# A change to a kernel

A Trainium2 kernel in raw Bass. Each change is traced through the code before it is run; then its result is given, and at the end why.

## The inputs

From the reference program:

~~~python
kernel_name = 'mk_gnn_resnorm_d1_gnn_r8_f7e9a5'
_drawn_inputs = setup_inputs
def setup_inputs(seed: int=0):
    np.random.seed(seed)
    _w = jnp.asarray
    def _rec_inputs():
        import jax
        import jax.numpy as jnp
        _gk = jax.random.key(seed)
        x = -0.000202 + 1 * jax.random.normal(jax.random.fold_in(_gk, 1), (12500, 64), jnp.float32)
        src = jax.random.randint(jax.random.fold_in(_gk, 2), (400000,), 0, 12500, jnp.int32)
        dst = jax.random.randint(jax.random.fold_in(_gk, 3), (400000,), 0, 12500, jnp.int32)
        _o = jnp.argsort(dst, stable=True)
        src = src[_o]
        dst = dst[_o]
        edge_attr_64 = -8.16379e-05 + 0.999858 * jax.random.normal(jax.random.fold_in(_gk, 12), (400000, 64), jnp.float32)
        edge_weight1 = jax.random.uniform(jax.random.fold_in(_gk, 13), (400000, 1), jnp.float32, 0.0, 0.999999)
        return (x, src, dst, edge_attr_64, edge_weight1)
    x, src, dst, edge_attr_64, edge_weight1 = _rec_inputs()
    def _L0_gnn_setup():
        import jax, jax.numpy as jnp
        import numpy as np
        N_SRC = 12500
        N_DST = 12500
        N_EDGES = 200000
        HID = 64
        key = jax.random.key(seed)
        ks = jax.random.split(key, 7)
        feat_src = jax.random.normal(ks[0], (N_SRC, HID), dtype=jnp.float32)
        review_feat = jax.random.normal(ks[1], (N_EDGES, HID), dtype=jnp.float32)
        edge_w = jax.random.uniform(ks[2], (N_EDGES, 1), dtype=jnp.float32)
        bound = float(np.sqrt(6.0 / (HID + HID)))
        node_w = jax.random.uniform(ks[3], (HID, HID), dtype=jnp.float32, minval=-bound, maxval=bound)
        review_w = jax.random.uniform(ks[4], (HID, HID), dtype=jnp.float32, minval=-bound, maxval=bound)
        src_idx = jax.random.randint(ks[5], (N_EDGES,), 0, N_SRC, dtype=jnp.int32)
        dst_idx = jax.random.randint(ks[6], (N_EDGES,), 0, N_DST, dtype=jnp.int32)
        return {'feat_src': feat_src, 'review_feat': review_feat, 'edge_w': edge_w, 'node_w': node_w, 'review_w': review_w, 'src_idx': src_idx, 'dst_idx': dst_idx}
    _L0_gnn_all = _L0_gnn_setup()
    _L0_gnn_in = {k: v for k, v in _L0_gnn_all.items() if k in ('node_w', 'review_w')}
    del _L0_gnn_all
    return {'x': x, 'src': src, 'dst': dst, 'edge_attr_64': edge_attr_64, 'edge_weight1': edge_weight1, 'L0_gnn_node_w': _L0_gnn_in['node_w'], 'L0_gnn_review_w': _L0_gnn_in['review_w']}
def setup_inputs(seed=0):
    import zlib
    import numpy as np
    out = dict(_drawn_inputs(seed))
    spreads = {}
    factors = {}
    for name, (base, spread) in spreads.items():
        noise = np.random.default_rng([zlib.crc32(name.encode()), seed]).standard_normal(out[name].shape)
        drawn = base * np.exp(spread * noise) if base else spread * noise
        out[name] = jnp.asarray(drawn.astype(out[name].dtype))
    for name, factor in factors.items():
        out[name] = (out[name] * factor).astype(out[name].dtype)
    return out
~~~

## The kernel

This version passes the check below. Parts that the changes do not touch are left out, as marked.

~~~python
from collections import namedtuple
from contextlib import ExitStack
import concourse.bass as bass
from concourse import mybir
ALU = mybir.AluOpType
ACT = mybir.ActivationFunctionType
F32 = mybir.dt.float32
F16 = mybir.dt.float16
BF16 = mybir.dt.bfloat16
I32 = mybir.dt.int32
U32 = mybir.dt.uint32
AX_X = mybir.AxisListType.X
P = 128
LO_BITS = 7
TILES = 25
CHUNK_SLOTS = 2
PARTS = 5
PART_BUFS = 3
WIN = 128
WIN_SHIFT = 7
GT = 18
HOT_BUFS = 3
SPAN = 7
UT = 16
SLOTS = 4
BATCH = 4
CYCLE = 16
UNITS = 116
STEPS = (2, 1, 2, 1, 2, 2, 1, 2, 1, 2)
LATE_UNITS = 4
PAD = 32
BEGUN = 2
FAR = -1000.0
LN_EPS = 1e-5
def build(nc, x, src, dst, attr, weight, node_w, review_w, out):
    NODES, F = x.shape
    EDGES = src.shape[0]
    CHUNK = P * TILES
    ALL_CHUNKS = EDGES // CHUNK
    GROUP = GT * P
    UNIT = UT * P
    COUNTED_FROM = UNITS * UNIT
    COUNTED = (EDGES - COUNTED_FROM) // P
    GROUPS = (COUNTED - 1) // GT + 1
    GT0 = COUNTED - (GROUPS - 1) * GT
    PER_PART = TILES // PARTS
    NS = GT * SPAN
    HI = (NODES - 1) // P + 1
    HALF = HI * SPAN // 2
    ROUND_GROUPS = len(STEPS)
    ROUNDS = (GROUPS - 1) // ROUND_GROUPS - 1
    BT = BATCH * UT
    BATCHES = UNITS // BATCH
    QUADS = P // PAD
    BLOCKS_U = UT // QUADS
    assert EDGES == ALL_CHUNKS * CHUNK and 2 * F == P
    assert sum(STEPS) == CYCLE and CYCLE == 4 * BATCH and SLOTS == BATCH and UNITS % BATCH == 0
    assert GROUPS - 1 == (ROUNDS + 1) * ROUND_GROUPS and UNITS == (ROUNDS + 1) * CYCLE + LATE_UNITS
    assert GT0 >= HOT_BUFS and GT % HOT_BUFS == 0 and UNITS <= P and GROUPS <= P
    assert TILES == PARTS * PER_PART and WIN == 1 << WIN_SHIFT and P == 1 << LO_BITS
    assert HI % 2 == 0 and HALF <= 512 and HI * SPAN <= 2048 and NS <= P and ALL_CHUNKS <= P
    MAX_WINDOWS = (NODES - 1) // WIN + 1
    ALL_WINDOWS = MAX_WINDOWS * ALL_CHUNKS
    late_rows = range(((UNITS - LATE_UNITS) * UNIT * NODES // EDGES - WIN) // P,
                      (UNITS * UNIT * NODES // EDGES + 2 * WIN) // P + 1)
    LATE_NODES = (late_rows[0] * P, (late_rows[-1] + 1) * P)
    J = 8
    middle = late_rows[len(late_rows) // 2]
    edges = sorted({*range(0, late_rows[0], J), late_rows[0], middle, *range(late_rows[-1] + 1, HI, J), HI})
    blocks = [(h, until - h) for h, until in zip(edges, edges[1:])]
    BLOCKS = len(blocks)
    late = [b for b, (h, _) in enumerate(blocks) if h in late_rows]
    early = [b for b in range(BLOCKS) if b not in late]
    ACT_BLOCKS = len(early) // 2 + 1
    assert late_rows[-1] + 1 < NODES // P and late_rows[0] > 0
    BY_P = NODES // P
    G_DST_DMAS = 1 + (GT - 1) // GT0 + 1
    with ExitStack() as ctx:
        def sb(name, shape, dt=F32):
            return ctx.enter_context(nc.sbuf_tensor(name, shape, dt))
        def ps(name, shape, dt=F32):
            return ctx.enter_context(nc.psum_tensor(name, shape, dt))
        def sem(name):
            return ctx.enter_context(nc.semaphore(name))
        sums = sb("sums", [P, NODES + WIN])
        rows = sb("rows", [P, SLOTS, UT, 2 * F])
        stage = [sb(f"stage{b}", [BT, 2, P], I32) for b in range(2)]
        stage_w = [sb(f"stage_w{b}", [BT, P]) for b in range(2)]
        unit_src = sb("unit_src", [BT, P])
        unit_rel = sb("unit_rel", [BT, P])
        unit_first = sb("unit_first", [BT, 1])
        first_at = sb("first_at", [BT, 2, BATCH * BLOCKS_U])
        first_mask = sb("first_mask", [BT, 2, BATCH * BLOCKS_U])
        quad_of = sb("quad_of", [BT, P])
        all_ones = sb("all_ones", [BT, P])
        part_i = sb("part_i", [P, 2], I32)
        part_f = sb("part_f", [P, 3])
        src_cols = sb("src_cols", [P, BATCH, BT], I32)
        rel_cols = sb("rel_cols", [P, BATCH, 2, BT])
        slot_dst = sb("slot_dst", [P, BATCH, BATCH * BLOCKS_U])
        unit_hot = [sb(f"unit_hot{b}", [P, UT, PAD]) for b in range(2)]
        slot_hot = [sb(f"slot_hot{b}", [P, BLOCKS_U, WIN]) for b in range(2)]
        unit_slots = [sb(f"unit_slots{b}", [P, BLOCKS_U * 2 * F]) for b in range(2)]
        x_tab = sb("x_tab", [P, HI, F])
        counts = sb("counts", [P, HI, NS])
        g_idx = sb("g_idx", [GT, 2, P], I32)
        g_w = sb("g_w", [GT, P])
        g_attr = sb("g_attr", [P, GT, F])
        hi_lo = sb("hi_lo", [GT, 2, P], I32)
        tile_first = sb("tile_first", [GT, 1])
        w_cut = sb("w_cut", [GT, 2, P], BF16)
        KEY, LO, REL, W1, W2, W0 = range(6)
        packed = sb("packed", [GT, W0, P])
        cols = sb("cols", [P, W0 + 1, GT])
        slot_rel = sb("slot_rel", [NS, 1])
        slot_no = sb("slot_no", [NS, 1])
        spread = sb("spread", [GT, NS])
        hot_key = [sb(f"hot_key{b}", [P, HI * SPAN], BF16) for b in range(HOT_BUFS)]
        hot_lo = [sb(f"hot_lo{b}", [P, 3, P], BF16) for b in range(HOT_BUFS)]
        hot_rel = sb("hot_rel", [P, GT, SPAN])
        x_sums = sb("x_sums", [P, NS])
        attr_sums = sb("attr_sums", [P, NS])
        fold = sb("fold", [P, F])
        slot_rows = sb("slot_rows", [NS, 2 * F])
        slot_scatter = sb("slot_scatter", [NS, WIN])
        column = sb("column", [P, WIN])
        count16 = sb("count16", [P, HI * SPAN], F16)
        ident = sb("ident", [P, P])
        eps = sb("eps", [P, 1])
        group_tab = sb("group_tab", [1, GROUPS], I32)
        unit_tab = sb("unit_tab", [1, UNITS], I32)
        flag_tab = sb("flag_tab", [1, 2], I32)
        room = counts[:, :, :].rearrange("p h n -> p (h n)")
        def part(at, np_, shape, dt=F32):
            size = 1
            for n in shape:
                size *= n
            flat = room[0:np_, at:at + size]
            flat = flat.bitcast(dt) if dt != F32 else flat
            return at + size, flat.rearrange("p (a b) -> p a b", a=shape[0])
        at, g_dst = part(0, GROUPS, [GT, P], I32)
        at, g_lo_hi = part(at, GROUPS, [2, GT])
        at, g_wide = part(at, GROUPS, [2, GT])
        at, g_bad = part(at, GROUPS, [1, 8])
        at, u_dst = part(at, UNITS, [UT, P], I32)
        at, u_lo_hi = part(at, UNITS, [2, UT])
        at, u_wide = part(at, UNITS, [2, UT])
        at, u_bad = part(at, UNITS, [1, 8])
        at, u_last = part(at, UNITS, [1, 1])
        at, slot_far = part(at, NS, [2, GT])
        at, bad_row = part(at, 1, [1, GROUPS + UNITS])
        at, u_rows = part(at, 1, [2, UNITS])
        at, g_worst = part(at, 1, [1, 2])
        at, calm = part(at, 1, [4, LATE_UNITS])
# ... lines 155 to 157 left out
        at, dst_i = part(0, ALL_CHUNKS, [1, CHUNK], I32)
        at, ones = part(at, P, [1, P])
        at, lo_diag = part(at, ALL_CHUNKS, [1, ALL_CHUNKS])
        at, lo_hi_col = part(at, ALL_CHUNKS, [1, 2])
        at, lo_hi_row = part(at, 1, [2, ALL_CHUNKS])
        at, windows_i = part(at, 1, [2, ALL_CHUNKS], I32)
        at, windows_f = part(at, 1, [2, ALL_CHUNKS])
        at, lo_all = part(at, P, [1, ALL_CHUNKS])
        at, base_tab = part(at, 1, [1, ALL_CHUNKS], I32)
        at, window_tab = part(at, 1, [1, ALL_CHUNKS + 1], I32)
        at, src_sb = part(at, P, [CHUNK_SLOTS, TILES], I32)
        at, dst_sb = part(at, P, [CHUNK_SLOTS, TILES], I32)
        at, w_sb = part(at, P, [CHUNK_SLOTS, TILES])
        at, dst_left = part(at, P, [1, TILES])
        at, scatter = part(at, P, [PART_BUFS, PER_PART * WIN])
# ... lines 173 to 189 left out
        unit_window_ps = turn_ps[:, 384:384 + WIN]
        batch_ps = attr_ps[:, P:P + 3 * BT]
        first_ps = attr_ps[:, P + 3 * BT:P + 3 * BT + BATCH * BLOCKS_U]
        window_ps = unit_ps
        REL_COL = (W0 + 1) * GT
# ... lines 195 to 212 left out
        batch_read = sem("batch_read")
        attr_landed = [sem(f"attr_landed{s}") for s in range(SLOTS)]
        gathers_begun = sem("gathers_begun")
        gathered = [sem(f"gathered{s}") for s in range(SLOTS)]
        unit_hot_made = sem("unit_hot_made")
        slot_hot_made = sem("slot_hot_made")
# ... lines 219 to 242 left out
        hot_ready = sem("hot_ready")
        counted = sem("counted")
        counts_read = sem("counts_read")
        attr_read = sem("attr_read")
# ... lines 247 to 265 left out
        def by_partition(dram, c):
            return dram[bass.ds(c * CHUNK, CHUNK)].rearrange("(p k) -> p k", k=TILES)
        def tiles_of(g):
            return GT0 if isinstance(g, int) and g == 0 else GT
        def edges_of(g):
            if isinstance(g, int) and g == 0:
                return bass.ds(COUNTED_FROM, GT0 * P)
            return bass.ds(COUNTED_FROM + GT0 * P + (g - 1) * GROUP, GROUP)
        def tiles_before(g):
            return 0 if isinstance(g, int) and g == 0 else (g - 1) * GT + GT0
        weights = weight.rearrange("e a -> (e a)")
        def is_narrow(eng):
            return eng.value_load(flag_tab[0:1, 0:1], min_val=0, max_val=1)
        def is_calm(eng):
            return eng.value_load(flag_tab[0:1, 1:2], min_val=0, max_val=1)
        Unit = namedtuple("Unit", "u i b")
        Batch = namedtuple("Batch", "q buf stage k")
        Step = namedtuple("Step", "g units batch added")
        def unit_at(r, i):
            return Unit(r * CYCLE + i, i % CYCLE, r * BATCH + i // BATCH)
        def batch_at(r, c):
            return Batch(r * BATCH + c, c % BATCH, c % 2, r * (BATCH // 2) + c // 2)
        def round_steps(r):
            i, adds = 0, r * (CYCLE + ROUND_GROUPS) + 1
            for n, size in enumerate(STEPS):
                units = [unit_at(r, k) for k in range(i, i + size)]
                begun = [k // BATCH for k in range(i, i + size) if k % BATCH == 0]
                batch = batch_at(r, begun[0] + 2) if begun else None
                if isinstance(r, int) and batch and batch.q >= BATCHES:
                    batch = None
                yield Step(r * ROUND_GROUPS + n + 1, units, batch, adds)
                i += size
                adds += size + 1
        last_units = [unit_at(ROUNDS + 1, i) for i in range(LATE_UNITS)]
        last_adds = (ROUNDS + 1) * (CYCLE + ROUND_GROUPS) + 1
        def each_unit(eng, do):
            with eng.Fori(0, ROUNDS + 1) as r:
                for i in range(CYCLE):
                    do(unit_at(r, i))
            for unit in last_units:
                do(unit)
        def at_chunk_slot(c):
            return c, c % CHUNK_SLOTS, c // CHUNK_SLOTS
        def each_chunk(eng, do):
            with eng.Fori(0, ALL_CHUNKS // CHUNK_SLOTS) as r:
                for s in range(CHUNK_SLOTS):
                    do(r * CHUNK_SLOTS + s, s, r)
            assert ALL_CHUNKS % CHUNK_SLOTS == 1
            return do(*at_chunk_slot(ALL_CHUNKS - 1))
        @block.sync
        def _(sp):
            def load_batch(batch):
                if not isinstance(batch.q, int) or batch.q >= 2:
                    sp.wait_ge(batch_turned, batch.q - 1)
                edges = bass.ds(batch.q * (BT * P), BT * P)
                for n, dram in enumerate((src, dst)):
                    sp.dma_start(stage[batch.stage][:, n, :], dram[edges].rearrange("(t e) -> t e", e=P)
                                 ).then_inc(batch_landed[batch.stage], 16)
                sp.dma_start(stage_w[batch.stage][:, :], weights[edges].rearrange("(t e) -> t e", e=P)
                             ).then_inc(batch_landed[batch.stage], 16)
            def load_attr(unit):
                s = unit.i % SLOTS
                if not isinstance(unit.u, int) or unit.u >= SLOTS:
                    sp.wait_ge(unit_summed, unit.u - SLOTS + 1 + BEGUN)
                sp.dma_start(rows[:, s, :, F:2 * F],
                             attr[bass.ds(unit.u * UNIT, UNIT), :].rearrange("(t e) f -> e t f", e=P)
                             ).then_inc(attr_landed[s], 16)
            def load_unit(unit):
                if unit.i % BATCH == 0:
                    c = unit.i // BATCH
                    batch = Batch(unit.b + 1, (c + 1) % BATCH, (c + 1) % 2, None)
                    if not isinstance(unit.b, int) or 2 <= batch.q < BATCHES:
                        load_batch(batch)
                load_attr(unit)
            def load_chunk(c, s, r):
                sp.wait_ge(slot_free[s], r + 1)
                sp.dma_start(src_sb[:, s, :], by_partition(src, c)).then_inc(src_landed[s], 16)
                sp.dma_start(dst_sb[:, s, :], by_partition(dst, c)).then_inc(edge_landed[s], 16)
                sp.dma_start(w_sb[:, s, :], by_partition(weights, c)).then_inc(edge_landed[s], 16)
                sp.dma_start(chunk_rows[:, s, :, F:2 * F],
                             attr[bass.ds(c * CHUNK, CHUNK), :].rearrange("(p k) f -> p k f", k=TILES)
                             ).then_inc(edge_landed[s], 16)
            for c in range(2):
                load_batch(batch_at(0, c))
            sp.dma_start(u_dst, dst[0:COUNTED_FROM].rearrange("(u t e) -> u t e", t=UT, e=P)).then_inc(u_dst_loaded, 16)
            sp.dma_start(g_dst[1:GROUPS, :, :], dst[COUNTED_FROM + GT0 * P:EDGES].rearrange(
                "(g t e) -> g t e", t=GT, e=P)).then_inc(g_dst_loaded, 16)
            for t0 in range(0, GT, GT0):
                n = min(GT0, GT - t0)
                sp.dma_start(g_dst[0:1, t0:t0 + n, :], dst[COUNTED_FROM:COUNTED_FROM + n * P].rearrange(
                    "(a t e) -> a t e", a=1, e=P)).then_inc(g_dst_loaded, 16)
            sp.dma_start(w_both[:, 0:F], node_w).then_inc(w_loaded, 16)
            sp.dma_start(w_both[:, F:2 * F], review_w).then_inc(w_loaded, 16)
            for i in range(SLOTS):
                load_attr(unit_at(0, i))
            sp.wait_ge(tables_ready, 1)
            with sp.If(is_narrow(sp) == 1):
                for i in range(SLOTS, CYCLE):
                    load_unit(unit_at(0, i))
                with sp.Fori(1, ROUNDS + 1) as r:
                    for i in range(CYCLE):
                        load_unit(unit_at(r, i))
                for unit in last_units:
                    load_unit(unit)
            with sp.Else():
                for s in range(SLOTS):
                    sp.wait_ge(attr_landed[s], 16)
                    sp.wait_ge(gathered[s], 16 * UT)
                sp.dma_start(dst_i[:, 0, :], dst.rearrange("(c e) -> c e", e=CHUNK)).then_inc(chunk_dst_loaded, 16)
                each_chunk(sp, load_chunk)
            for n, b in enumerate(early + late):
                h0, j = blocks[b]
                if n < ACT_BLOCKS:
                    sp.wait_ge(act_scaled, n + 1)
                else:
                    sp.wait_ge(pool_scaled, n - ACT_BLOCKS + 1)
                whole = min(j, BY_P - h0)
                if whole:
                    sp.dma_start(out[h0 * P:(h0 + whole) * P, :].rearrange("(h l) f -> l h f", l=P),
                                 x_tab[:, h0:h0 + whole, :]).then_inc(stored, 16)
                if whole < j:
                    sp.dma_start(out[BY_P * P:NODES, :], x_tab[0:NODES - BY_P * P, BY_P, :]).then_inc(stored, 16)
            sp.wait_ge(stored, 16 * (sum(h0 < BY_P for h0, _ in blocks) + (BY_P < HI)))
        @block.gpsimd
        def _(pool):
            def gather_unit(unit):
                s, c = unit.i % SLOTS, unit.i // BATCH
                pool.wait_ge(src_ready, unit.b + 1)
                if not isinstance(unit.u, int) or unit.u >= SLOTS:
                    pool.wait_ge(unit_summed, unit.u - SLOTS + 1 + BEGUN)
                pool.sem_inc(gathers_begun, 1)
                for t in range(UT):
                    k = unit.i % BATCH * UT + t
                    pool.indirect_dma_start(
                        out=rows[:, s, t, 0:F], out_offset=None, in_=x,
                        in_offset=bass.IndirectOffsetOnAxis(ap=src_cols[:, c, k:k + 1].bitcast(U32), axis=0),
                    ).then_inc(gathered[s], 16)
            def gather_chunk(c, s, r):
                pool.wait_ge(src_landed[s], (r + 1) * 16)
                pool.wait_ge(slot_free[s], r + 1)
                pool.sem_inc(gathers_begun, 1)
                for k in range(TILES):
                    pool.indirect_dma_start(
                        out=chunk_rows[:, s, k, 0:F], out_offset=None, in_=x,
                        in_offset=bass.IndirectOffsetOnAxis(ap=src_sb[:, s, k:k + 1].bitcast(U32), axis=0),
                    ).then_inc(chunk_gathered[s][k // PER_PART], 16)
            pool.memset(ident[:, :], 0.0).then_inc(masks_made, 1)
            pool.memset(first_mask[:, 0, :], 1.0).then_inc(masks_made, 1)
            pool.memset(first_mask[:, 1, :], 0.0).then_inc(masks_made, 1)
            pool.iota(quad_of[:, :], pattern=[[1, QUADS], [0, PAD]], base=0, channel_multiplier=0,
                      allow_small_or_imprecise_dtypes=True).then_inc(masks_made, 1)
            pool.iota(part_i[:, 0:1], pattern=[[0, 1]], base=0, channel_multiplier=1).then_inc(masks_made, 1)
            pool.iota(column[:, :], pattern=[[1, WIN]], base=0, channel_multiplier=0,
                      allow_small_or_imprecise_dtypes=True).then_inc(masks_made, 1)
            pool.wait_ge(masks_made, 6)
            pool.affine_select(out=ident[:, :], in_=ident[:, :], compare_op=ALU.not_equal, fill=1.0,
                               base=0, pattern=[[-1, P]], channel_multiplier=1).then_inc(masks_made, 1)
            pool.affine_select(out=first_mask[:, 0, :], in_=first_mask[:, 0, :], compare_op=ALU.is_ge, fill=0.0,
                               base=0, pattern=[[-QUADS, BATCH * BLOCKS_U]], channel_multiplier=1
                               ).then_inc(masks_made, 1)
            pool.affine_select(out=first_mask[:, 1, :].rearrange("p (u b) -> p u b", u=BATCH),
                               in_=first_mask[:, 1, :].rearrange("p (u b) -> p u b", u=BATCH),
                               compare_op=ALU.not_equal, fill=-1.0,
                               base=0, pattern=[[-UT, BATCH], [0, BLOCKS_U]], channel_multiplier=1
                               ).then_inc(masks_made, 1)
            pool.wait_ge(masks_made, 9)
            pool.affine_select(out=first_mask[:, 0, :], in_=first_mask[:, 0, :], compare_op=ALU.is_ge, fill=0.0,
                               base=QUADS - 1, pattern=[[QUADS, BATCH * BLOCKS_U]], channel_multiplier=-1
                               ).then_inc(masks_made, 1)
            pool.memset(spread[:, :], 1.0).then_inc(pool_made, 1)
            pool.memset(fold[:, :], 0.0).then_inc(pool_made, 1)
            pool.iota(count16[:, :], pattern=[[1, HI * SPAN]], base=0, channel_multiplier=0,
                      allow_small_or_imprecise_dtypes=True).then_inc(pool_made, 1)
            pool.iota(slot_far[:, 0, :], pattern=[[-SPAN, GT]], base=0, channel_multiplier=1,
                      allow_small_or_imprecise_dtypes=True).then_inc(pool_made, 1)
            pool.wait_ge(pool_made, 4)
            pool.affine_select(out=fold[:, :], in_=fold[:, :], compare_op=ALU.not_equal, fill=1.0,
                               base=0, pattern=[[-1, F]], channel_multiplier=1).then_inc(pool_made, 1)
            pool.affine_select(out=spread[:, :], in_=spread[:, :], compare_op=ALU.is_ge, fill=0.0,
                               base=0, pattern=[[1, NS]], channel_multiplier=-SPAN).then_inc(pool_made, 1)
            pool.wait_ge(pool_made, 6)
            pool.affine_select(out=fold[:, :], in_=fold[:, :], compare_op=ALU.not_equal, fill=1.0,
                               base=-F, pattern=[[-1, F]], channel_multiplier=1).then_inc(pool_made, 1)
            pool.affine_select(out=spread[:, :], in_=spread[:, :], compare_op=ALU.is_ge, fill=0.0,
                               base=SPAN - 1, pattern=[[-1, NS]], channel_multiplier=SPAN).then_inc(pool_made, 1)
            for i in range(SLOTS):
                gather_unit(unit_at(0, i))
            pool.wait_ge(tables_ready, 1)
            with pool.If(is_narrow(pool) == 1):
                for i in range(SLOTS, CYCLE):
                    gather_unit(unit_at(0, i))
                with pool.Fori(1, ROUNDS + 1) as r:
                    for i in range(CYCLE):
                        gather_unit(unit_at(r, i))
                for unit in last_units:
                    gather_unit(unit)
            with pool.Else():
                for s in range(SLOTS):
                    pool.wait_ge(attr_landed[s], 16)
                    pool.wait_ge(gathered[s], 16 * UT)
                each_chunk(pool, gather_chunk)
            for n, b in enumerate((early + late)[ACT_BLOCKS:]):
                h0, j = blocks[b]
                y = x_tab[:, h0:h0 + j, :]
                pool.wait_ge(rstd_ready, ACT_BLOCKS + n + 1)
                pool.tensor_tensor(y, y, rstd[:, h0:h0 + j].unsqueeze(2).to_broadcast([P, j, F]), ALU.mult
                                   ).then_inc(pool_scaled, 1)
        @block.vector
        def _(dve):
            steps = 0
            def step(ins):
                nonlocal steps
                steps += 1
                ins.then_inc(dve_step, 1)
                dve.wait_ge(dve_step, steps)
            def prepare_batch(batch):
                dve.wait_ge(batch_landed[batch.stage], (batch.k + 1) * 48)
                if not isinstance(batch.q, int) or batch.q >= 1:
                    dve.wait_ge(batch_turned, batch.q)
                src_i, dst_i = stage[batch.stage][:, 0, :], stage[batch.stage][:, 1, :]
                dve.tensor_reduce(unit_first[:, :], dst_i, AX_X, ALU.min).then_inc(batch_step, 1)
                dve.tensor_copy(unit_src[:, :], src_i)
                dve.wait_ge(batch_step, batch.q + 1)
                dve.tensor_scalar(unit_rel[:, :], dst_i, unit_first[:, 0:1], None, ALU.subtract)
                dve.tensor_scalar(first_at[:, :, :], first_mask[:, :, :], unit_first[:, 0:1], None, ALU.mult
                                  ).then_inc(batch_prepared, 1)
            def take_src(batch):
                dve.wait_ge(batch_read, batch.q + 1)
                dve.tensor_copy(src_cols[:, batch.buf, :], batch_ps[:, 0:BT]).then_inc(src_ready, 1)
            def make_unit_hot(unit):
                h, k = unit.i % 2, unit.i % BATCH * UT
                dve.wait_ge(batch_read, unit.b + 1)
                dve.wait_ge(unit_summed, unit.u - 1 + BEGUN)
                hot = unit_hot[h][:, :, 0:SPAN]
                rel, w = (rel_cols[:, unit.i // BATCH, n, k:k + UT].unsqueeze(2).to_broadcast([P, UT, SPAN])
                          for n in range(2))
                dve.tensor_tensor(hot, column[:, 0:SPAN].unsqueeze(1).to_broadcast([P, UT, SPAN]), rel, ALU.is_equal
                                  ).then_inc(unit_hot_made, 1)
                dve.wait_ge(unit_hot_made, unit.u * 2 + 1)
                dve.tensor_tensor(hot, hot, w, ALU.mult).then_inc(unit_hot_made, 1)
            def make_slot_hot(unit):
                k = unit.i % BATCH * BLOCKS_U
                dve.wait_ge(batch_read, unit.b + 1)
                dve.wait_ge(unit_multiplied, unit.u - 1 + BEGUN)
                dve.tensor_tensor(slot_hot[unit.i % 2][:, :, :],
                                  column[:, :].unsqueeze(1).to_broadcast([P, BLOCKS_U, WIN]),
                                  slot_dst[:, unit.i // BATCH, k:k + BLOCKS_U].unsqueeze(2).to_broadcast(
                                      [P, BLOCKS_U, WIN]), ALU.is_equal).then_inc(slot_hot_made, 1)
            def copy_unit(unit):
                dve.wait_ge(unit_summed, unit.u + 1 + BEGUN)
                dve.tensor_copy(unit_slots[unit.i % 2][:, :], unit_ps[:, :]).then_inc(unit_copied, 1)
            def add_unit(unit, before):
                base = dve.value_load(unit_tab[0:1, bass.ds(unit.u, 1)], min_val=0, max_val=NODES - 1)
                dve.wait_ge(added, before)
                dve.wait_ge(unit_multiplied, unit.u + 1 + BEGUN)
                dve.tensor_tensor(sums[:, bass.ds(base, WIN)], sums[:, bass.ds(base, WIN)], unit_window_ps, ALU.add
                                  ).then_inc(added, 1)
            def add_chunk(c, s, r, first=None):
# ... lines 524 to 531 left out
                with dve.Fori(first, until) as w:
# ... lines 533 to 546 left out
                    to = nc.s_assert_within(
                        base + (w - first) * WIN, 0, NODES - 1, skip_runtime_bounds_check_because=
                        "a chunk's last window begins at or before its largest dst, which is a node")
                    dve.tensor_tensor(sums[:, bass.ds(to, WIN)], sums[:, bass.ds(to, WIN)],
                                      window_ps[:, 0:WIN], ALU.add).then_inc(window_added, 1)
                dve.sem_inc(slot_free[s], 1)
                return until
            def make_chunk_tables():
                dve.wait_ge(chunk_dst_loaded, 16)
                dve.memset(ones, 1.0)
                dve.tensor_reduce(lo_hi_col[:, 0, 1:2], dst_i[:, 0, :], AX_X, ALU.max)
                step(dve.tensor_reduce(lo_hi_col[:, 0, 0:1], dst_i[:, 0, :], AX_X, ALU.min))
                dve.tensor_scalar(lo_diag[:, 0, :], ident[0:ALL_CHUNKS, 0:ALL_CHUNKS], lo_hi_col[:, 0, 0:1], None,
                                  ALU.mult).then_inc(chunk_cols, 1)
# ... lines 561 to 571 left out
                for s in range(CHUNK_SLOTS):
                    dve.sem_inc(slot_free[s], 1)
                dve.sem_inc(window_added, 1)
                dve.sem_inc(left_ready, 1)
                dve.sem_inc(chunk_tables, 1)
            def prepare(g):
                nt = tiles_of(g)
                dve.wait_ge(g_rows_landed, (g + 1) * 48)
                if not (isinstance(g, int) and g == 0):
                    dve.wait_ge(turned, g)
                src_i, dst_i, w_i = g_idx[0:nt, 0, :], g_idx[0:nt, 1, :], g_w[0:nt, :]
                cut, pack, parts = w_cut[0:nt, :, :], packed[0:nt, :, :], hi_lo[0:nt, :, :]
                dve.tensor_reduce(tile_first[0:nt, :], dst_i, AX_X, ALU.min).then_inc(prep_step, 1)
                dve.tensor_scalar(parts[:, 0, :], src_i, LO_BITS, None, ALU.arith_shift_right)
                dve.tensor_scalar(parts[:, 1, :], src_i, P - 1, None, ALU.bitwise_and)
# ... lines 587 to 598 left out
            def make_hot(g, tiles):
                n0 = tiles_before(g)
                for t in tiles:
                    h = t % HOT_BUFS
                    if t >= HOT_BUFS:
                        dve.wait_ge(counted, n0 + t - HOT_BUFS + 1)
                    dve.tensor_scalar(hot_key[h][:, :], count16[:, :], cols[:, KEY, t:t + 1], None, ALU.is_equal)
                    made = dve.scalar_tensor_tensor(
                        hot_lo[h][:, :, :], count16[:, 0:P].unsqueeze(1).to_broadcast([P, 3, P]), cols[:, LO, t:t + 1],
                        cols[:, W1:W0 + 1, t].unsqueeze(2).to_broadcast([P, 3, P]), ALU.is_equal, ALU.mult)
                    made.then_inc(hot_ready, 1)
            def begin_hot(g):
                dve.wait_ge(cols_ready, g + 1)
                n0, nt = tiles_before(g), tiles_of(g)
                if not (isinstance(g, int) and g == 0):
                    dve.wait_ge(counted, n0)
                rel = hot_rel[:, 0:nt, :]
                dve.tensor_tensor(rel, column[:, 0:SPAN].unsqueeze(1).to_broadcast([P, nt, SPAN]),
# ... lines 617 to 622 left out
            def make_slots_hot(g):
                dve.wait_ge(cols_ready, g + 1)
                dve.tensor_scalar(slot_scatter[:, :], column[0:NS, :], slot_rel[:, 0:1], None, ALU.is_equal
                                  ).then_inc(slots_hot, 1)
            def add_slots(g, before):
                base = dve.value_load(group_tab[0:1, bass.ds(g, 1)], min_val=0, max_val=NODES - 1)
                dve.wait_ge(added, before)
                dve.wait_ge(slots_multiplied, g + 1)
                dve.tensor_tensor(sums[:, bass.ds(base, WIN)], sums[:, bass.ds(base, WIN)],
                                  slot_window_ps, ALU.add).then_inc(added, 1)
            def total_nodes():
                dve.wait_ge(x_tab_loaded, 32 if NODES % P else 16)
                for h0, j in blocks:
                    made = dve.tensor_reduce(x_total[:, h0:h0 + j], x_tab[:, h0:h0 + j, :], AX_X, ALU.add)
                made.then_inc(totals_ready, 1)
                dve.wait_ge(totals_ready, 1)
            def centre(b):
                h0, j = blocks[b]
                y = x_tab[:, h0:h0 + j, :]
                dve.scalar_tensor_tensor(y, x_total[:, h0:h0 + j].unsqueeze(2).to_broadcast([P, j, F]), -1.0 / F, y,
                                         ALU.mult, ALU.add).then_inc(centred, 1)
# ... lines 644 to 663 left out
            def sums_are_ready(adds):
                dve.wait_ge(added, adds)
                dve.sem_inc(sums_ready, 1)
            dve.wait_ge(masks_made, 6)
            step(dve.tensor_scalar(part_i[:, 1:2], part_i[:, 0:1], QUADS - 1, None, ALU.bitwise_and))
            step(dve.tensor_copy(part_f[:, 0:1], part_i[:, 1:2]))
            dve.tensor_scalar(quad_of[:, :], quad_of[:, :], part_f[0:BT, 0:1], None, ALU.is_equal)
            dve.memset(all_ones[:, :], 1.0)
            step(dve.tensor_scalar(part_i[:, 1:2], part_i[:, 0:1], PAD - 1, None, ALU.bitwise_and))
# ... lines 673 to 688 left out
            step(dve.scalar_tensor_tensor(slot_far[:, 1, :], slot_far[:, 1, :], float(P), slot_far[:, 0, :],
                                          ALU.mult, ALU.add))
            dve.tensor_reduce(slot_no[:, :], slot_far[:, 1, :], AX_X, ALU.min)
            dve.tensor_scalar(spread[0:1, :], spread[0:1, :], 1.0, None, ALU.subtract)
            take_src(batch_at(0, 1))
            dve.wait_ge(u_dst_loaded, 16)
            dve.tensor_reduce(u_lo_hi[:, 0, :], u_dst, AX_X, ALU.min)
            step(dve.tensor_reduce(u_lo_hi[:, 1, :], u_dst, AX_X, ALU.max))
            dve.wait_ge(g_dst_loaded, G_DST_DMAS * 16)
            dve.tensor_reduce(g_lo_hi[:, 0, :], g_dst, AX_X, ALU.min)
            step(dve.tensor_reduce(g_lo_hi[:, 1, :], g_dst, AX_X, ALU.max))
            for lo_hi, wide in ((u_lo_hi, u_wide), (g_lo_hi, g_wide)):
# ... lines 701 to 704 left out
            for wide, bad in ((u_wide, u_bad), (g_wide, g_bad)):
                dve.tensor_reduce(bad[:, 0, 0:1], wide[:, 0, :], AX_X, ALU.max)
                dve.tensor_reduce(bad[:, 0, 1:2], wide[:, 1, :], AX_X, ALU.max)
                made = dve.tensor_reduce(bad[:, 0, 2:3], wide[:, 1, :], AX_X, ALU.min)
            step(made)
            for bad in (u_bad, g_bad):
# ... lines 711 to 731 left out
            step(dve.tensor_tensor(calm[:, 2, :], calm[:, 0, :], calm[:, 1, :], ALU.mult))
            step(dve.tensor_reduce(calm[:, 3, 0:1], calm[:, 2, :], AX_X, ALU.min))
            dve.tensor_copy(flag_tab[:, 1:2], calm[:, 3, 0:1])
            step(dve.tensor_reduce(g_worst[:, 0, 0:1], bad_row[:, 0, :], AX_X, ALU.max))
# ... lines 736 to 745 left out
            with dve.If(narrow == 1):
                prepare(0)
                begin_hot(0)
                make_hot(0, range(HOT_BUFS, GT0))
                make_slots_hot(0)
                prepare(1)
                begin_hot(1)
                make_unit_hot(unit_at(0, 0))
                def step_of(at, ahead):
# ... lines 755 to 772 left out
                    make_slots_hot(g)
                    if not (isinstance(g, int) and g == GROUPS - 1):
                        prepare(g + 1)
                        if at.batch:
                            take_src(at.batch)
                        begin_hot(g + 1)
                def run_steps(r, after):
                    steps_ = list(round_steps(r))
                    for at, next_ in zip(steps_, [*(s.units for s in steps_[1:]), after]):
                        step_of(at, next_[0:1])
                with dve.Fori(0, ROUNDS) as r:
# ... lines 784 to 805 left out
                with dve.If(calm_now == 0):
                    dve.sem_inc(sums_ready, 1)
                    finish(early, 0)
            with dve.Else():
# ... lines 810 to 812 left out
                dve.wait_ge(window_added, until + 1)
                dve.sem_inc(sums_ready, 2)
                finish(early, 0)
            finish(late, len(early))
        @block.scalar
        def _(act):
            def load_rows(g):
                nt = tiles_of(g)
                for dram, to in ((src, g_idx[0:nt, 0, :]), (dst, g_idx[0:nt, 1, :]), (weights, g_w[0:nt, :])):
                    act.dma_start(to, dram[edges_of(g)].rearrange("(t e) -> t e", e=P)).then_inc(g_rows_landed, 16)
            def load_attr(g):
                act.dma_start(g_attr[:, 0:tiles_of(g), :], attr[edges_of(g), :].rearrange("(t e) f -> e t f", e=P)
                              ).then_inc(g_attr_landed, 16)
            def read_batch(batch):
                act.wait_ge(batch_turned, batch.q + 1)
                act.activation(slot_dst[:, batch.buf, :], first_ps, ACT.Identity, bias=part_f[:, 1:2])
                act.activation(rel_cols[:, batch.buf, :, :].rearrange("p n t -> p (n t)"), batch_ps[:, BT:3 * BT],
                               ACT.Copy).then_inc(batch_read, 1)
            def copy_unit(unit):
                act.wait_ge(unit_summed, unit.u + 1 + BEGUN)
                act.wait_ge(unit_multiplied, unit.u - 1 + BEGUN)
                act.activation(unit_slots[unit.i % 2][:, :], unit_ps[:, :], ACT.Copy).then_inc(unit_copied, 1)
            def read_cols(g):
                act.wait_ge(turned, g + 1)
                if not isinstance(g, int) or g >= 1:
                    act.wait_ge(slots_hot, g)
                nt = tiles_of(g)
                act.activation(slot_rel[0:nt * SPAN, :], turn_ps[0:nt * SPAN, REL_COL:REL_COL + 1], ACT.Identity,
                               bias=slot_no[0:nt * SPAN, 0:1])
                act.activation(cols[:, :, 0:nt], turn_ps[:, 0:REL_COL].rearrange("p (q t) -> p q t", t=GT)[:, :, 0:nt],
                               ACT.Copy).then_inc(cols_ready, 1)
            def read_slots(g):
                act.wait_ge(slots_turned, g + 1)
                act.activation(slot_rows[:, :], slot_rows_ps, ACT.Copy).then_inc(slots_read, 1)
            def read_counts(g, tiles):
                n0 = tiles_before(g)
                for t in tiles:
                    act.wait_ge(counted, n0 + t + 1)
                    if t == 0 and not (isinstance(g, int) and g == 0):
                        act.wait_ge(x_summed, g)
                    act.activation(
                        counts[:, :, t * SPAN:(t + 1) * SPAN].rearrange("p (a h) d -> p a h d", a=2),
                        count_ps[t % 2][:, :, 0:HALF].rearrange("p a (h d) -> p a h d", d=SPAN), ACT.Copy
                    ).then_inc(counts_read, 1)
            def read_attr(g):
                for odd in range(2):
                    half = slice(odd * F, (odd + 1) * F)
                    tiles = slice(odd, tiles_of(g), 2)
                    last = act.activation(attr_sums[half, :].rearrange("p (t d) -> p t d", d=SPAN)[:, tiles, :],
                                          attr_ps[half, 0:NS].rearrange("p (t d) -> p t d", d=SPAN)[:, tiles, :],
                                          ACT.Copy)
                last.then_inc(attr_read, 1)
            def read_x_sums(g):
                act.wait_ge(x_summed, g + 1)
                ns = tiles_of(g) * SPAN
                act.activation(x_sums[:, 0:ns], x_sums_ps[:, 0:ns], ACT.Copy).then_inc(x_read, 1)
            act.sem_inc(unit_copied, BEGUN)
            load_rows(0)
            load_attr(0)
# ... lines 872 to 881 left out
            with act.If(is_narrow(act) == 1):
                read_cols(0)
                load_rows(1)
                read_counts(0, range(GT0))
                read_attr(0)
                load_attr(1)
# ... lines 888 to 890 left out
                def step_of(at):
# ... lines 892 to 898 left out
                    read_attr(g)
                    if not (isinstance(g, int) and g == GROUPS - 1):
                        load_attr(g + 1)
                        if at.batch:
                            read_batch(at.batch)
                        read_cols(g + 1)
                        if not (isinstance(g, int) and g == GROUPS - 2):
                            load_rows(g + 2)
                    read_x_sums(g)
# ... lines 908 to 913 left out
            def square_and_root(n):
                h0, j = blocks[(early + late)[n]]
                act.wait_ge(out_added, n + 1)
                if n >= 2:
                    act.wait_ge(var_ready, n - 1)
                act.activation(square[:, n % 2, 0:j, :], x_tab[:, h0:h0 + j, :], ACT.Square).then_inc(squared, 1)
                act.wait_ge(var_ready, n + 1)
                act.activation(std[:, h0:h0 + j], var[:, h0:h0 + j], ACT.Sqrt, bias=eps[:, :], scale=1.0 / F
                               ).then_inc(std_ready, 1)
# ... lines 923 to 933 left out
        def _(pe):
            def turn_batch(batch):
                pe.wait_ge(batch_prepared, batch.q + 1)
                if not isinstance(batch.q, int) or batch.q >= 1:
                    pe.wait_ge(batch_read, batch.q)
                    pe.wait_ge(src_ready, batch.q)
                pe.matmul(first_ps, quad_of[:, :], first_at[:, 0, :], start=True, stop=False)
                pe.matmul(first_ps, all_ones[:, :], first_at[:, 1, :], start=False, stop=True)
                for n, from_ in enumerate((unit_src, unit_rel, stage_w[batch.stage])):
                    done = pe.transpose(batch_ps[:, n * BT:(n + 1) * BT], from_[:, :], ident[0:BT, 0:BT])
                done.then_inc(batch_turned, 1)
            def sum_unit(unit):
                s, h = unit.i % SLOTS, unit.i % 2
                pe.wait_ge(unit_hot_made, unit.u * 2 + 2)
                pe.wait_ge(attr_landed[s], (unit.b + 1) * 16)
                pe.wait_ge(gathered[s], (unit.b + 1) * (16 * UT))
                pe.wait_ge(unit_copied, unit.u + BEGUN)
                for b in range(BLOCKS_U):
                    for j in range(QUADS):
                        t = b * QUADS + j
                        done = pe.matmul(unit_ps[j * PAD:(j + 1) * PAD, b * 2 * F:(b + 1) * 2 * F],
                                         unit_hot[h][:, t, :], rows[:, s, t, :], start=True, stop=True)
                done.then_inc(unit_summed, 1)
            def multiply_unit(unit, before):
                pe.wait_ge(unit_copied, unit.u + 1 + BEGUN)
                pe.wait_ge(slot_hot_made, unit.u + 1)
                pe.wait_ge(added, before)
                for b in range(BLOCKS_U):
                    done = pe.matmul(unit_window_ps, unit_slots[unit.i % 2][:, b * 2 * F:(b + 1) * 2 * F],
                                     slot_hot[unit.i % 2][:, b, :], start=(b == 0), stop=(b == BLOCKS_U - 1))
                done.then_inc(unit_multiplied, 1)
            def sum_chunk(c, s, r, first=None):
# ... lines 966 to 968 left out
                with pe.Fori(first, until) as w:
                    pe.wait_ge(edge_landed[s], (r + 1) * 48)
                    pe.wait_ge(window_added, w + 1)
                    for k in range(TILES):
# ... lines 973 to 976 left out
                        done = pe.matmul(window_ps[:, 0:WIN], chunk_rows[:, s, k, :],
                                         scatter[:, q % PART_BUFS, i * WIN:(i + 1) * WIN],
                                         start=(k == 0), stop=(k == TILES - 1))
                        if i == PER_PART - 1 and q < PARTS - PART_BUFS:
                            done.then_inc(part_used[q], 1)
                    done.then_inc(window_summed, 1)
                return until
            def turn_cols(g):
                pe.wait_ge(prepared, g + 1)
                if not isinstance(g, int) or g >= 1:
                    pe.wait_ge(cols_ready, g)
                nt = tiles_of(g)
                pe.matmul(turn_ps[0:nt * SPAN, REL_COL:REL_COL + 1], spread[0:nt, 0:nt * SPAN], tile_first[0:nt, 0:1],
                          start=True, stop=True)
                for q in range(W0):
                    pe.transpose(turn_ps[:, q * GT:q * GT + nt], packed[0:nt, q, :], ident[0:nt, 0:nt])
                pe.transpose(turn_ps[:, W0 * GT:W0 * GT + nt], g_w[0:nt, :], ident[0:nt, 0:nt]).then_inc(turned, 1)
            def count_tiles(g, tiles):
                n0 = tiles_before(g)
                for t in tiles:
                    h, b = t % HOT_BUFS, t % 2
                    pe.wait_ge(hot_ready, n0 + t + 1)
                    if t % 2 == 0:
                        until = min(t + 2, tiles_of(g))
                        pe.matmul(attr_ps[0:(until - t) * F, t * SPAN:until * SPAN],
                                  g_attr[:, t:until, :].rearrange("p t f -> p (t f)"),
                                  hot_rel[:, t:until, :].rearrange("p t d -> p (t d)"), start=True, stop=True)
                    if not (isinstance(g, int) and n0 + t < 2):
                        pe.wait_ge(counts_read, n0 + t - 1)
                    for i in range(3):
                        for a in range(2):
                            last = pe.matmul(count_ps[b][:, a, 0:HALF], hot_lo[h][:, i, :],
                                             hot_key[h][:, a * HALF:(a + 1) * HALF], start=(i == 0), stop=(i == 2))
                    last.then_inc(counted, 1)
            def wait_attr(g):
                pe.wait_ge(g_attr_landed, (g + 1) * 16)
                if not isinstance(g, int) or g >= 1:
                    pe.wait_ge(attr_read, g)
            def sum_x(g, batch=None):
                ns = tiles_of(g) * SPAN
                pe.wait_ge(counts_read, tiles_before(g) + tiles_of(g))
                if not isinstance(g, int) or g >= 1:
                    pe.wait_ge(slots_read, g)
                for hi in range(HI):
                    if hi == HI // 2:
                        if batch:
                            pe.wait_ge(attr_read, g + 1)
                            turn_batch(batch)
                        if not (isinstance(g, int) and g == GROUPS - 1):
                            turn_cols(g + 1)
                    half = hi % 2
# ... lines 1028 to 1030 left out
            def turn_slots(g):
                pe.wait_ge(x_read, g + 1)
                pe.wait_ge(attr_read, g + 1)
                pe.matmul(slot_rows_ps[:, 0:F], x_sums[:, :], fold[:, :], start=True, stop=True)
                pe.matmul(slot_rows_ps[:, F:2 * F], attr_sums[:, :], fold[:, :], start=True, stop=True
                          ).then_inc(slots_turned, 1)
            def multiply_slots(g, before):
                pe.wait_ge(added, before)
                pe.wait_ge(slots_read, g + 1)
                pe.wait_ge(slots_hot, g + 1)
                pe.matmul(slot_window_ps, slot_rows[:, :], slot_scatter[:, :], start=True, stop=True
                          ).then_inc(slots_multiplied, 1)
            def multiply_out(which, before, ready):
                pe.wait_ge(sums_ready, ready)
                for n, b in enumerate(which, before):
                    h0, j = blocks[b]
                    if n >= 2:
                        pe.wait_ge(out_added, n - 1)
                    for i in range(j):
                        last = pe.matmul(out_ps[n % 2][:, i, :], sums[:, (h0 + i) * P:(h0 + i + 1) * P], w_t[:, :],
                                         start=True, stop=True)
                    last.then_inc(out_multiplied, 1)
            pe.sem_inc(unit_summed, BEGUN)
            pe.sem_inc(unit_multiplied, BEGUN)
            pe.wait_ge(masks_made, 10)
            turn_batch(batch_at(0, 0))
# ... lines 1057 to 1069 left out
            with pe.If(is_narrow(pe) == 1):
                turn_cols(0)
                wait_attr(0)
                pe.wait_ge(src_ready, 2)
                count_tiles(0, range(GT0))
                pe.wait_ge(x_tab_loaded, 32 if NODES % P else 16)
                sum_x(0)
                def step_of(at, turned_batch):
# ... lines 1078 to 1083 left out
                    for n, from_ in enumerate(range(0, GT, 2 * HOT_BUFS)):
                        count_tiles(g, range(from_, min(GT, from_ + 2 * HOT_BUFS)))
                        if n < len(units):
                            multiply_unit(units[n], at.added + n)
# ... lines 1088 to 1091 left out
                def run_steps(r):
                    batch = None
                    for at in round_steps(r):
                        step_of(at, batch)
                        batch = at.batch
# ... lines 1097 to 1111 left out
            with pe.Else():
                pe.wait_ge(x_tab_loaded, 32 if NODES % P else 16)
                pe.wait_ge(g_attr_landed, 16)
                pe.wait_ge(chunk_cols, 1)
# ... lines 1116 to 1124 left out
INPUTS = ["x", "src", "dst", "edge_attr_64", "edge_weight1", "L0_gnn_node_w", "L0_gnn_review_w"]
def kernel(**inputs):
# ... lines 1127 to 1131 left out
    for name in INPUTS:
        a = np.ascontiguousarray(inputs[name])
        arrays[name] = a
        args.append(nc.dram_tensor(name, a.shape, mybir.dt.from_np(a.dtype), kind="ExternalInput").ap())
    out = nc.dram_tensor("out", arrays["x"].shape, F32, kind="ExternalOutput").ap()
    build(nc, *args, out)
    result = run_bass_kernel_spmd(nc, [arrays], core_ids=[0])
    return result.results[0]["out"]
~~~

## The check

Each version is built for the chip and then run in the instruction-level simulator with its race detector on. The run must end, and the outputs must be finite and agree with the reference within bounds. A version can fail by a data race, a semaphore race, a deadlock, NaN or inf, wrong values, a read of memory that it has not written, or a refusal by the build. The simulator fills memory that was never written with NaN and refuses most reads of bytes that still belong to an earlier tile.

## Change 1, to the kernel above

~~~diff
--- before.py
+++ after.py
@@ -29,6 +29,8 @@
 STEPS = (2, 1, 2, 1, 2, 2, 1, 2, 1, 2)
 LATE_UNITS = 4
 PAD = 32
+BURST = 4
+LEAD = 28
 BEGUN = 2
 FAR = -1000.0
 LN_EPS = 1e-5
@@ -48,6 +50,7 @@
     HI = (NODES - 1) // P + 1
     HALF = HI * SPAN // 2
     ROUND_GROUPS = len(STEPS)
+    BATCH_TILES = ROUND_GROUPS * GT * BATCH // CYCLE
     ROUNDS = (GROUPS - 1) // ROUND_GROUPS - 1
     BT = BATCH * UT
     BATCHES = UNITS // BATCH
@@ -388,6 +391,10 @@
             sp.wait_ge(stored, 16 * (sum(h0 < BY_P for h0, _ in blocks) + (BY_P < HI)))
         @block.gpsimd
         def _(pool):
+            def tiles_counted(unit, t):
+                at = GT0 + (unit.i % BATCH * UT + t) * BATCH_TILES // BT - LEAD
+                after = unit.b * BATCH_TILES + at
+                return min(after, COUNTED) if isinstance(after, int) else after
             def gather_unit(unit):
                 s, c = unit.i % SLOTS, unit.i // BATCH
                 pool.wait_ge(src_ready, unit.b + 1)
@@ -395,6 +402,11 @@
                     pool.wait_ge(unit_summed, unit.u - SLOTS + 1 + BEGUN)
                 pool.sem_inc(gathers_begun, 1)
                 for t in range(UT):
+                    if t % BURST == 0 and (not isinstance(unit.u, int) or unit.u >= SLOTS):
+                        after = tiles_counted(unit, t)
+                        if not isinstance(after, int) or after > 0:
+                            pool.wait_ge(counted, after)
+                            pool.sem_inc(gathers_begun, 1)
                     k = unit.i % BATCH * UT + t
                     pool.indirect_dma_start(
                         out=rows[:, s, t, 0:F], out_offset=None, in_=x,
~~~

### Trace

1. Hunks in order. Hunk 1 adds constants `BURST = 4` and `LEAD = 28`. Hunk 2 adds `BATCH_TILES = ROUND_GROUPS * GT * BATCH // CYCLE`. Hunk 3 adds `tiles_counted` on the gpsimd engine, which only computes a wait value. Hunk 4 adds, before every fourth gather of units 4 and up, `pool.wait_ge(counted, after)` and `pool.sem_inc(gathers_begun, 1)`. No buffer, bank, shape or index changes.

2. Constants. COUNTED_FROM = 116·2048 = 237568, so COUNTED = 162432/128 = 1269. GROUPS = 71, GT0 = 9, ROUNDS = 6, BT = 64, BATCH_TILES = 10·18·4/16 = 45, exact. Sixteen units per round therefore go with 180 counted tiles, four batches of 45. The rate matches.

3. What does `counted` mean? The PE attaches `last.then_inc(counted, 1)` to each tile's last matmul. DVE waits `counted, n0 + t - HOT_BUFS + 1` and ACT waits `n0 + t + 1`, both with base zero. The value after group g is 9 + 18g, ending at 1269. The Trainium skill's TensorE page says matmuls complete in program order, so value N names one particular matmul. No printed line clears it. A threshold met by ambiguous increments is not found.

4. Values by hand. Unit 4 (b=1, i=4): t=0 gives 45+9-28 = 26; t=12 gives 12·45//64 = 8, so 34. Unit 5 last burst: 28·45//64 = 19, so 45. Unit 6: 56. Unit 7: 60·45//64 = 42, so 68. Every round adds 180. The last burst is `t=12`, since bursts begin at 0, 4, 8, 12.

5. Can the gather wait for a tile which the PE counts only after that unit is summed? `round_steps` puts units 0,1 in group 1; 2 in 2; 3,4 in 3; 5 in 4; 6,7 in 5; 8,9 in 6; 10 in 7; 11,12 in 8; 13 in 9; 14,15 in 10. Tiles counted before those groups start: 9, 27, 45, 63, 81, 99, 117, 135, 153, 171. The PE part of `step_of` around the sums is partly left out, so the worst placement among a step's own lines is its start.

6. Compare last-burst need against step start. Unit 4: 34 ≤ 45. 5: 45 ≤ 63. 6 and 7: 56, 68 ≤ 81. 8 and 9: 79, 90 ≤ 99. 10: 101 ≤ 117. 11 and 12: 113, 124 ≤ 135. 13: 135 ≤ 153. 14 and 15: 146, 158 ≤ 171. In round 1, units 16 and 17 need 169 and 180 against 189; 18 needs 191 against 207; 19 needs 203 against 225. The smallest margin is 9 tiles, so even a sum placed six tiles early would be served.

7. Middle and end. r=3, i=9: 540+90 = 630 against 639. r=6, i=15: 1080+158 = 1238 ≤ 1251. Last units have b=28: unit 112 needs 1249, 113 needs 1260, 114 would need 1271 and 115 would need 1283; both are capped by `min(after, COUNTED)` to 1269. `last_units` belong to no `round_steps` entry of rounds 0 to 6, so their sums are not in a counting step; the lines placing them are left out. Round 6 stays below the cap, so the lack of `min` on register values is harmless.

8. Could counting wait on the delayed gathers through DVE or ACT? `make_hot` waits on `counted`. `make_unit_hot(unit)` waits `unit_summed, unit.u - 1 + BEGUN`, meaning unit u-2 is summed; made one unit ahead, this reaches only units of the current or earlier steps. `copy_unit` and `add_unit` concern a step's own units. Those units' gathers need only tiles before the step, by step 6. Attribute loads on SP never wait on `counted`. No cycle appears.

9. Other path. Before `tables_ready` only units 0 to 3 are gathered; `unit.u >= SLOTS` is false, so no new wait runs. In the Else branch `gather_chunk` is unchanged. The wide path cannot stall on `counted`.

10. Does the additional `gathers_begun` increment upset a waiter? The printed code has no wait on it; a left-out line cannot be judged. It ends at 116 + 4·112 = 564 on the narrow path, against `gathered` reaching 7424.

11. Data. `src_cols` reuse and `rows` reuse keep `src_ready` and `unit_summed` waits, and `sum_unit` still needs the full `(unit.b + 1) * (16 * UT)`. Later gathers lose no order. A wait on a loop expression already exists in `unit.u - SLOTS + 1 + BEGUN`; `isinstance` guards both `min` and `> 0`.

12. Weighing: only ordering is added. The riskiest access is unit 9's (and 17's) burst wait, closed by `- LEAD` with margin 9, and the tail by `min(after, COUNTED)`. The forecast is a pass, with remaining doubt in left-out PE step lines.

Verdict before the run: it passes the check (chance of passing: 90 in 100).

### Result

The version passed the check. It also gave the right result on a Trainium2 chip.

## Why change 1 passed

A near version was refused by the build:

~~~text
negative_wait: it waits on a semaphore against a negative constant, or a register that may be negative, for which a chip waits for ever: leave such a wait out: ['Pool_tmp_1344', 'Pool_tmp_1359', 'Pool_tmp_1374', 'Pool_tmp_1389', 'Pool_tmp_1407', 'Pool_tmp_1422', 'Pool_tmp_1437']
loaded_wait: it waits on a semaphore against a value that is loaded from memory and that nothing bounds; a chip waits for ever on a negative one: load it with value_load(min_val=, max_val=), which asserts them, or wait against max(value, 0): ['Pool_tmp_1344', 'Pool_tmp_1359', 'Pool_tmp_1374', 'Pool_tmp_1389', 'Pool_tmp_1407', 'Pool_tmp_1422', 'Pool_tmp_1437']
~~~

From that version to this one:

~~~diff
--- before.py
+++ after.py
@@ -51,5 +51,5 @@
     HALF = HI * SPAN // 2
     ROUND_GROUPS = len(STEPS)
-    ROUND_TILES = ROUND_GROUPS * GT
+    BATCH_TILES = ROUND_GROUPS * GT * BATCH // CYCLE
     ROUNDS = (GROUPS - 1) // ROUND_GROUPS - 1
     BT = BATCH * UT
@@ -393,6 +393,6 @@
         def _(pool):
             def tiles_counted(unit, t):
-                at = (unit.i * UT + t) * ROUND_TILES // (CYCLE * UT)
-                after = GT0 + (unit.u - unit.i) // CYCLE * ROUND_TILES + at - LEAD
+                at = GT0 + (unit.i % BATCH * UT + t) * BATCH_TILES // BT - LEAD
+                after = unit.b * BATCH_TILES + at
                 return min(after, COUNTED) if isinstance(after, int) else after
             def gather_unit(unit):
@@ -407,4 +407,5 @@
                         if not isinstance(after, int) or after > 0:
                             pool.wait_ge(counted, after)
+                            pool.sem_inc(gathers_begun, 1)
                     k = unit.i % BATCH * UT + t
                     pool.indirect_dma_start(
~~~

The new wait takes its threshold from a loop register and subtracts `LEAD`. The message states the rule: no wait against a value that may be negative, or against one that is loaded from memory and that nothing bounds.

In the loop `pool.Fori(1, ROUNDS + 1)`, `unit.b` is r·4+c, so the first threshold is 4·45+9−28 = 161. The line `after = unit.b * BATCH_TILES + at` is a plain multiple of the register plus a constant, and it was accepted. For constants, `after > 0` and `min(after, COUNTED)` do the guarding.

The near version computes the same numbers through `(unit.u - unit.i) // CYCLE * ROUND_TILES`. Its offset GT0 + at − LEAD is negative while `at` is below 19, which holds for tile indices 0, 4, …, 24. Those are seven bursts, and each list names seven registers. Likely the builder loses the lower bound of the register at the division and takes that term as possibly 0. The true minimum is also 161, so a hang on the chip is unlikely (not run).

The added `sem_inc(gathers_begun, 1)` differs too, but neither message concerns it.

Progress holds as well: among the units that belong to a step, the tightest burst wants 90 tiles (unit 9) where 99 are counted before its step.

The trace in hindsight. The forecast was right. Step 6 decided it: recounted, the last-burst needs stay at least 9 tiles below each step's start, and steps 4 and 7 give 26, 1238 and 1249 correctly. 

There is a gap. Step 11 accepted the register wait because one "already exists" and because `isinstance` guards `min` and `> 0`. It never asked whether an unguarded register threshold could be negative or unbounded, which is the fault of the near version. The minimum of 161, in a form that the builder accepted, closes that.

Steps 5, 7 and 10 leaned on left-out lines: the placement of the sums, the tail units, and any wait on `gathers_begun`. The simulator run settles the first two as free of deadlock there, and the chip run gave the right result.

To carry over. When a semaphore wait takes a threshold computed from a loop register minus a lead, check its smallest value and also whether the expression lets the builder bound it; here a form with a floor division of the register was refused and a multiple of it plus a constant was accepted.
